# A change to a kernel

A Trainium2 kernel in raw Bass. Each change is traced through the code before it is run; then its result is given, and at the end why.

## The inputs

From the reference program:

~~~python
kernel_name = 'mk_gnn_preln_d1_gnn_r32_46c8c8'
_drawn_inputs = setup_inputs
def setup_inputs(seed: int=0):
    np.random.seed(seed)
    _w = jnp.asarray
    def _rec_inputs():
        import jax
        import jax.numpy as jnp
        _gk = jax.random.key(seed)
        x = -0.000202 + 1 * jax.random.normal(jax.random.fold_in(_gk, 1), (3125, 128), jnp.float32)
        _s = jax.random.randint(jax.random.fold_in(_gk, 2), (25000,), 0, 3125, jnp.int32)
        _d = jax.random.randint(jax.random.fold_in(_gk, 3), (25000,), 0, 3125, jnp.int32)
        _loop = jnp.arange(3125, dtype=jnp.int32)
        src = jnp.concatenate([_s, _d, _loop])
        dst = jnp.concatenate([_d, _s, _loop])
        _o = jnp.argsort(dst, stable=True)
        src = src[_o]
        dst = dst[_o]
        edge_type_32 = jax.random.randint(jax.random.fold_in(_gk, 12), (53125,), 0, 32, jnp.int32)
        edge_weight = jax.random.uniform(jax.random.fold_in(_gk, 13), (53125,), jnp.float32, 0.0, 1)
        return (x, src, dst, edge_type_32, edge_weight)
    x, src, dst, edge_type_32, edge_weight = _rec_inputs()
    def _L0_gnn_setup():
        import jax, jax.numpy as jnp
        import numpy as np
        import math
        N_NODES = 50000
        N_EDGES = 50000
        IN_CH = 128
        OUT_CH = 128
        N_REL = 32
        key = jax.random.key(seed)
        k1, k2, k3, k4, k5, k6 = jax.random.split(key, 6)
        x = jax.random.normal(k1, (N_NODES, IN_CH), dtype=jnp.float32)
        edge_index = jax.random.randint(k2, (2, N_EDGES), 0, N_NODES, dtype=jnp.int64)
        edge_type = jax.random.randint(k3, (N_EDGES,), 0, N_REL, dtype=jnp.int64)
        edge_norm = jax.random.uniform(k4, (N_EDGES,), dtype=jnp.float32)
        stdv = 1.0 / math.sqrt(IN_CH)
        weight_relation = jax.random.uniform(k5, (N_REL, IN_CH, OUT_CH), dtype=jnp.float32, minval=-stdv, maxval=stdv)
        root = jax.random.uniform(k6, (IN_CH, OUT_CH), dtype=jnp.float32, minval=-stdv, maxval=stdv)
        return {'x': x, 'weight_relation': weight_relation, 'root': root, 'edge_index': edge_index, 'edge_type': edge_type, 'edge_norm': edge_norm, 'dim': N_NODES}
    _L0_gnn_all = _L0_gnn_setup()
    _L0_gnn_in = {k: v for k, v in _L0_gnn_all.items() if k in ('weight_relation', 'root')}
    del _L0_gnn_all
    return {'x': x, 'src': src, 'dst': dst, 'edge_type_32': edge_type_32, 'edge_weight': edge_weight, 'L0_gnn_weight_relation': _L0_gnn_in['weight_relation'], 'L0_gnn_root': _L0_gnn_in['root']}
def setup_inputs(seed=0):
    import zlib
    import numpy as np
    out = dict(_drawn_inputs(seed))
    spreads = {}
    factors = {}
    for name, (base, spread) in spreads.items():
        noise = np.random.default_rng([zlib.crc32(name.encode()), seed]).standard_normal(out[name].shape)
        drawn = base * np.exp(spread * noise) if base else spread * noise
        out[name] = jnp.asarray(drawn.astype(out[name].dtype))
    for name, factor in factors.items():
        out[name] = (out[name] * factor).astype(out[name].dtype)
    return out
~~~

## The kernel

This version passes the check below.

~~~python
import math
import numpy as np
import concourse.bass as bass
from concourse import mybir
F32 = mybir.dt.float32
F32R = mybir.dt.float32r
I32 = mybir.dt.int32
U32 = mybir.dt.uint32
ALU = mybir.AluOpType
ACT = mybir.ActivationFunctionType
AX = mybir.AxisListType
P = 128
NODES, FEAT, RELS, EDGES = 3125, 128, 32, 53125
EPS = 1e-5
GROUPS = -(-NODES // P)
FULL_GROUPS, TAIL_NODES = NODES // P, NODES % P
COLS = -(-EDGES // P)
SLOTS = 512
IN_ROWS = COLS * P // SLOTS
FULL_IN_ROWS, TAIL_EDGES = EDGES // SLOTS, EDGES % SLOTS
FOUR, PART = 4, P // 4
BLK = IN_ROWS
assert IN_ROWS * SLOTS == COLS * P and IN_ROWS - FULL_IN_ROWS == 1
ROW_BITS = 17
SEG_ONE = 4096
assert NODES * RELS < 2 ** ROW_BITS and NODES < SEG_ONE
KEY_BASE = 0x40000000
SECOND_KEY = float(2 ** 65)
PAD_KEY = 1.7014118e38
SEG_TYPES = 12
FIRST_ROWS = NODES * SEG_TYPES
STEPS = ((0, 8), (8, 4), (12, 8), (20, 8), (28, 4))
STEP_TYPES = 8
BANK = 512
BANK_TYPES = BANK // FEAT
assert sum(n for _, n in STEPS) == RELS and all(n % BANK_TYPES == 0 for _, n in STEPS)
STAGE = 4
HBANK, HBANKS = 4, 4
BATCH = 4
BODY = 8
RING = 104
X_PARTS = 3
LAPS = COLS // RING
COPY_LAG, TURN_LAG, OUT_LAG = 2, 3, 5
SPARE = (7, 6)
LAP_BODIES = RING // BODY
assert COLS == LAPS * RING and RING % BODY == 0 and BODY == 2 * BATCH
MRING, SRING = 8, 4
assert BODY % MRING == 0
ACT_EVERY, ACT_AHEAD = 5, 3
FLAG_AT = 52
COPY_AHEAD = 2
SHARE = 3
MISS = 1e-6
def windows():
    n = COLS // FOUR
    k = np.arange(n + 1)
    ways = np.array([math.lgamma(n + 1) - math.lgamma(i + 1) - math.lgamma(n - i + 1) for i in k])
    shares = np.arange(1, 4096) / 4096
    at_most = []
    for q in shares:
        chances = np.ones(1)
        for rank in range(FOUR):
            p = sum(math.comb(FOUR, i) * q ** i * (1 - q) ** (FOUR - i) for i in range(rank + 1, FOUR + 1))
            chances = np.convolve(chances, np.exp(ways + k * math.log(p) + (n - k) * math.log(max(1 - p, 1e-300))))
        at_most.append(np.cumsum(chances))
    at_most = np.array(at_most)
    top = [float(shares[np.argmax(at_most[:, c] <= MISS)]) if at_most[-1, c] <= MISS else 1.0
           for c in range(COLS)]
    seam = SEG_TYPES / RELS
    def node(q):
        return NODES * (q / seam if q < seam else (1 - q) / (1 - seam))
    found = []
    for c in range(COLS):
        low, high = 1 - top[COLS - 1 - c], top[c]
        at = [node(low), node(high)] + ([float(NODES)] if low < seam < high else [])
        found.append((max(0, int(min(at))) // 2 * 2, min(NODES + 1, int(max(at)) // 2 * 2 + 2)))
    return found
def build(nc, x, src, dst, edge_type, edge_weight, w_rel, root, limits, out):
    table_rows = nc.dram_tensor("table", (NODES * RELS, FEAT), F32, kind="Internal").ap()
    first_rows = table_rows[0:FIRST_ROWS, :]
    first_table = first_rows.rearrange("(n r) f -> n (r f)", r=SEG_TYPES)
    second_table = table_rows[FIRST_ROWS:, :].rearrange("(n r) f -> n (r f)", r=RELS - SEG_TYPES)
    window = windows()
    units = [(t0, n, g) for t0, n in STEPS for g in range(GROUPS)]
    UNITS = len(units)
    FIRST_UNITS = GROUPS * sum(t0 < SEG_TYPES for t0, _ in STEPS)
    prods = [0]
    for _, n, _ in units:
        prods.append(prods[-1] + n // BANK_TYPES)
    WIDE = max(b - a for a, b in window)
    banks = [(b * BANK, min(GROUPS * P, (b + 1) * BANK)) for b in range(-(-GROUPS * P // BANK))]
    last_col = [max(c for c, (a, e) in enumerate(window) if a < hi and e > lo) for lo, hi in banks]
    done = sorted(range(len(banks)), key=lambda b: (last_col[b], -b))
    early_col = {u: i for i, u in enumerate(range(FLAG_AT + SHARE - 1, UNITS, SHARE))}
    EARLY = len(early_col)
    early_banks = [b for b in range(len(banks)) if b < HBANK]
    assert all(hi <= early_banks[-1] * BANK + BANK for _, hi in window[:EARLY])
    act_cols = list(range(EARLY + ACT_AHEAD, COLS, ACT_EVERY))
    dve_cols = [c for c in range(COLS) if c not in act_cols]
    from contextlib import ExitStack
    ctx = ExitStack()
    with ctx:
        def sb(name, shape, dt=F32):
            return ctx.enter_context(nc.sbuf_tensor(name, shape, dt))
        def sem(name):
            return ctx.enter_context(nc.semaphore(name))
        x_sb = sb("x_sb", [P, GROUPS, FEAT])
        iota = sb("iota", [P, GROUPS * P])
        ident = sb("ident", [P, P])
        w_hi = sb("w_hi", [P, RELS * FEAT], F32R)
        w_lo = sb("w_lo", [P, RELS * FEAT], F32R)
        root_hi = sb("root_hi", [P, FEAT], F32R)
        root_lo = sb("root_lo", [P, FEAT], F32R)
        hT_hi = sb("hT_hi", [P, GROUPS * P], F32R)
        hT_lo = sb("hT_lo", [P, GROUPS * P], F32R)
        stage = sb("stage", [P, STAGE, STEP_TYPES * FEAT])
        key = sb("key", [P, 2, SLOTS])
        wgt = sb("wgt", [P, SLOTS])
        swap = sb("swap", [P, 2, SLOTS // 2], I32)
        kept = sb("kept", [P, SLOTS // 2])
        row_idx = sb("row_idx", [P, COLS], U32)
        ring_idx = sb("ring_idx", [P, RING], U32)
        src_abs = sb("src_abs", [P, COLS])
        seg_s = sb("seg_s", [P, COLS])
        place = sb("place", [P, COLS])
        turned = sb("turned", [P, COLS])
        tmp_i = sb("tmp_i", [P, COLS], I32)
        limit = sb("limit", [P, 2, COLS])
        late = sb("late", [P, 2])
        late_i = sb("late_i", [1, 1], I32)
        outside = sb("outside", [P, 1])
        long_f = sb("long_f", [1, 1])
        long_i = sb("long_i", [1, 1], I32)
        stats = sb("stats", [P, GROUPS, 6])
        mean_var = sb("mean_var", [P, GROUPS, 2])
        dev = sb("dev", [P, GROUPS])
        rstd = sb("rstd", [P, GROUPS])
        shift = sb("shift", [P, GROUPS])
        m_hi = sb("m_hi", [P, MRING, FEAT], F32R)
        m_lo = sb("m_lo", [P, MRING, FEAT], F32R)
        sel = sb("sel", [P, SRING, WIDE], F32R)
        act_sel = w_hi[:, 0:2 * WIDE].rearrange("p (s c) -> p s c", c=WIDE)
        dist = stage[:, 2:4, :].rearrange("p s c -> p (s c)")
        one = sb("one", [P, 1])
        ring = sb("ring", [P, RING * FEAT])
        rows = ring[:, :].rearrange("p (s f) -> p s f", f=FEAT)
        w_raw = ring[:, 0:RELS * FEAT]
        h_raw = ring[:, 4096:4096 + GROUPS * P].rearrange("p (g f) -> p g f", f=FEAT)
        hT_raw = ring[:, 7296:7296 + GROUPS * P]
        e_all = ring[:, 10496:10496 + 5 * SLOTS]
        e_w = e_all[0:IN_ROWS, 0:SLOTS]
        e_stage = stage[0:IN_ROWS, :, :].rearrange("p s c -> p (s c)").bitcast(I32)
        e_int = e_stage[:, 0:3 * SLOTS].rearrange("p (a c) -> p a c", c=SLOTS)
        e_seg, e_turn, e_place = (e_all[0:IN_ROWS, (1 + i) * SLOTS:(2 + i) * SLOTS] for i in range(3))
        e_hi = e_stage[:, 3 * SLOTS:4 * SLOTS]
        e_low = e_stage[:, 4 * SLOTS:5 * SLOTS]
        four_key = e_stage[:, 5 * SLOTS:8 * SLOTS].bitcast(F32)
        half_w, four_w = e_all[0:IN_ROWS, SLOTS:2 * SLOTS], e_all[0:IN_ROWS, 2 * SLOTS:4 * SLOTS]
        root_raw = e_all[:, 4 * SLOTS:4 * SLOTS + FEAT]
        psum = ctx.enter_context(nc.psum_tensor("psum", [P, 8, 512], F32))
        acc = psum[:, :, :].rearrange("p b c -> p (b c)")
        const_ready = sem("const_ready")
        pads_ready = sem("pads_ready")
        edges_in = sem("edges_in")
        weights_in = sem("weights_in")
        x_in = [sem(f"x_in{k}") for k in range(X_PARTS)]
        limit_in = sem("limit_in")
        w_in = [sem(f"w_in{q}") for q in range(len(STEPS))]
        root_in = sem("root_in")
        key_step = sem("key_step")
        four_step = sem("four_step")
        edges_t = sem("edges_t")
        sort_in = sem("sort_in")
        sort_step = sem("sort_step")
        ln_step = sem("ln_step")
        dev_ready = sem("dev_ready")
        h_ready = sem("h_ready")
        h_t = sem("h_t")
        hT_copied = sem("hT_copied")
        hT_hi_ready = sem("hT_hi_ready")
        hT_lo_ready = sem("hT_lo_ready")
        w_hi_ready = sem("w_hi_ready")
        w_lo_ready = sem("w_lo_ready")
        root_ready = sem("root_ready")
        prod_ready = sem("prod_ready")
        prod_copied = sem("prod_copied")
        stored = [sem(f"stored{s}") for s in range(STAGE)]
        late_ready = sem("late_ready")
        decode = sem("decode")
        turn = sem("turn")
        late_seen = sem("late_seen")
        stat_step = sem("stat_step")
        check = sem("check")
        sel_ready = sem("sel_ready")
        dist_ready = sem("dist_ready")
        act_sel_ready = sem("act_sel_ready")
        pass_summed = sem("pass_summed")
        outside_t = sem("outside_t")
        long_ready = sem("long_ready")
        sums_copied = sem("sums_copied")
        sums_turned = sem("sums_turned")
        idx_ready = sem("idx_ready")
        gathered = [sem(f"gathered{k}") for k in range(2)]
        batch_begun = sem("batch_begun")
        hi_ready = sem("hi_ready")
        col_ready = sem("col_ready")
        col_summed = sem("col_summed")
        out_ready = sem("out_ready")
        out_stored = sem("out_stored")
        CHECKED = 4
        NSTEP = int(math.log2(SLOTS)) * (int(math.log2(SLOTS)) + 1) // 2
        SORT_OPS, FOUR_OPS = 6, 7
        block = ctx.enter_context(nc.Block())
        @block.sync
        def _(sp):
            sp.wait_ge(pads_ready, 3)
            for i, a in enumerate((src, dst, edge_type)):
                sp.dma_start(e_int[0:FULL_IN_ROWS, i, :],
                             a[0:FULL_IN_ROWS * SLOTS].rearrange("(p c) -> p c", c=SLOTS)).then_inc(edges_in, 16)
            per = FULL_GROUPS // X_PARTS
            sp.wait_ge(pads_ready, 4)
            for k in range(X_PARTS):
                sp.dma_start(x_sb[:, k * per:(k + 1) * per, :],
                             x[k * per * P:(k + 1) * per * P, :].rearrange("(g p) f -> p g f", p=P)).then_inc(x_in[k], 16)
            sp.dma_start(x_sb[0:TAIL_NODES, FULL_GROUPS, :], x[FULL_GROUPS * P:NODES, :]).then_inc(x_in[-1], 16)
            for q, (t0, n) in enumerate(STEPS):
                sp.dma_start(w_raw[:, t0 * FEAT:(t0 + n) * FEAT].rearrange("d (r o) -> d r o", o=FEAT),
                             w_rel[t0:t0 + n].rearrange("r d o -> d r o")).then_inc(w_in[q], 16)
            for u, (t0, n, g) in enumerate(units):
                nodes = slice(g * P, min((g + 1) * P, NODES))
                table, t0 = (first_table, t0) if t0 < SEG_TYPES else (second_table, t0 - SEG_TYPES)
                sp.wait_ge(prod_copied, prods[u + 1])
                sp.dma_start(table[nodes, t0 * FEAT:(t0 + n) * FEAT],
                             stage[0:nodes.stop - nodes.start, u % STAGE, 0:n * FEAT]).then_inc(stored[u % STAGE], 16)
            for k, b in enumerate(done):
                g = b * BANK // P
                sp.wait_ge(out_ready, k + 1)
                if g < FULL_GROUPS:
                    sp.dma_start(out[g * P:(g + 4) * P, :].rearrange("(g p) f -> p g f", p=P),
                                 x_sb[:, g:g + 4, :]).then_inc(out_stored, 16)
                else:
                    sp.dma_start(out[g * P:NODES, :], x_sb[0:TAIL_NODES, g, :]).then_inc(out_stored, 16)
            for s in range(STAGE):
                sp.wait_ge(stored[s], 16 * len(range(s, UNITS, STAGE)))
            sp.wait_ge(out_stored, 16 * len(banks))
        @block.gpsimd
        def _(pool):
            nc.gpsimd.memset(ident[:], 0.0).then_inc(const_ready, 1)
            pool.wait_ge(const_ready, 1)
            nc.gpsimd.affine_select(out=ident[:], in_=ident[:], compare_op=ALU.not_equal, fill=1.0, base=0,
                                    pattern=[[-1, P]], channel_multiplier=1).then_inc(const_ready, 1)
            nc.gpsimd.memset(key[:, :, COLS:SLOTS], PAD_KEY).then_inc(const_ready, 1)
            nc.gpsimd.memset(wgt[:, COLS:SLOTS], 0.0).then_inc(const_ready, 1)
            nc.gpsimd.iota(iota[:], pattern=[[1, GROUPS * P]], base=0, channel_multiplier=0,
                           allow_small_or_imprecise_dtypes=True).then_inc(const_ready, 1)
            nc.gpsimd.memset(one[:], 1.0).then_inc(const_ready, 1)
            def w_low(q):
                c = slice(STEPS[q][0] * FEAT, sum(STEPS[q]) * FEAT)
                pool.wait_ge(w_hi_ready, q + 1)
                nc.gpsimd.tensor_tensor(w_lo[:, c], w_raw[:, c], w_hi[:, c], ALU.subtract).then_inc(w_lo_ready, 1)
            w_low(0)
            pool.wait_ge(ln_step, 3)
            for g in range(GROUPS):
                nc.gpsimd.tensor_scalar(h_raw[:, g, :], x_sb[:, g, :], rstd[:, g:g + 1], shift[:, g:g + 1],
                                        ALU.mult, ALU.add).then_inc(h_ready, 1)
            for c in range(-(-GROUPS // 4)):
                pool.wait_ge(hT_hi_ready, c + 1)
                s = slice(c * 512, min(GROUPS * P, (c + 1) * 512))
                nc.gpsimd.tensor_tensor(hT_lo[:, s], hT_raw[:, s], hT_hi[:, s], ALU.subtract).then_inc(hT_lo_ready, 1)
            for q in range(1, len(STEPS)):
                w_low(q)
            pool.wait_ge(root_ready, 1)
            nc.gpsimd.tensor_tensor(root_lo[:], root_raw, root_hi[:], ALU.subtract).then_inc(root_ready, 1)
            pool.wait_ge(late_ready, 1)
            nc.gpsimd.partition_all_reduce(late[:, 1:2], late[:, 0:1], P, bass.bass_isa.ReduceOp.max).then_inc(late_seen, 1)
            pool.wait_ge(late_seen, 1)
            nc.gpsimd.tensor_copy(late_i[:], late[0:1, 1:2]).then_inc(late_seen, 1)
            pool.wait_ge(late_seen, 2)
            is_late = pool.value_load(late_i[0:1, 0:1], min_val=0, max_val=1)
            def table_stored(units):
                for s in range(STAGE):
                    pool.wait_ge(stored[s], 16 * len(range(s, units, STAGE)))
            table_stored(FIRST_UNITS)
            pool.wait_ge(idx_ready, 1)
            pool.wait_ge(w_lo_ready, len(STEPS))
            pool.wait_ge(root_ready, 2)
            pool.wait_ge(h_t, -(-GROUPS // 4))
            pool.wait_ge(hT_lo_ready, -(-GROUPS // 4))
            def gather(b0, from_rows=table_rows):
                for s in range(b0 * BATCH, (b0 + 1) * BATCH):
                    nc.gpsimd.indirect_dma_start(
                        out=rows[:, s, :], out_offset=None, in_=from_rows,
                        in_offset=bass.IndirectOffsetOnAxis(ap=ring_idx[:, s:s + 1], axis=0),
                    ).then_inc(gathered[b0 % 2], 16)
            PER_LAP = RING // BATCH
            def first_lap(b, from_rows):
                if b >= 2:
                    pool.wait_ge(gathered[b % 2], 16 * BATCH * (b // 2))
                gather(b, from_rows)
            with pool.If(is_late > 0):
                table_stored(UNITS)
                for b in range(PER_LAP):
                    first_lap(b, table_rows)
            with pool.Else():
                for b in range(PER_LAP):
                    first_lap(b, first_rows)
            table_stored(UNITS)
            with pool.Fori(1, LAPS) as lap:
                for b in range(PER_LAP):
                    if b % 2 == 0:
                        pool.wait_ge(idx_ready, (lap - 1) * (RING // BODY) + b // 2 + 2)
                    pool.wait_ge(gathered[b % 2], lap * (16 * BATCH * PER_LAP // 2) + 16 * BATCH * (b // 2))
                    pool.sem_inc(batch_begun, 1)
                    gather(b)
        @block.scalar
        def _(act):
            act.wait_ge(pads_ready, 3)
            for i, a in enumerate((src, dst, edge_type)):
                act.dma_start(e_int[FULL_IN_ROWS:IN_ROWS, i, 0:TAIL_EDGES],
                              a[FULL_IN_ROWS * SLOTS:EDGES].rearrange("(p c) -> p c", p=1)).then_inc(edges_in, 16)
            act.dma_start(e_w[0:FULL_IN_ROWS, :],
                          edge_weight[0:FULL_IN_ROWS * SLOTS].rearrange("(p c) -> p c", c=SLOTS)).then_inc(weights_in, 16)
            act.dma_start(e_w[FULL_IN_ROWS:IN_ROWS, 0:TAIL_EDGES],
                          edge_weight[FULL_IN_ROWS * SLOTS:EDGES].rearrange("(p c) -> p c", p=1)).then_inc(weights_in, 16)
            act.dma_start(root_raw, root).then_inc(root_in, 16)
            act.dma_start(limit[:], limits.partition_broadcast(P)).then_inc(limit_in, 16)
            def w_high(q):
                c = slice(STEPS[q][0] * FEAT, sum(STEPS[q]) * FEAT)
                act.wait_ge(w_in[q], 16)
                nc.scalar.activation(w_hi[:, c], w_raw[:, c], ACT.Copy).then_inc(w_hi_ready, 1)
            w_high(0)
            act.wait_ge(ln_step, 1)
            nc.scalar.activation(dev[:], rstd[:], ACT.Sqrt).then_inc(dev_ready, 1)
            for c in range(-(-GROUPS // 4)):
                s = slice(c * 512, min(GROUPS * P, (c + 1) * 512))
                n = s.stop - s.start
                act.wait_ge(h_t, c + 1)
                nc.scalar.activation(hT_raw[:, s], psum[:, c % 4, 0:n], ACT.Relu).then_inc(hT_copied, 1)
                nc.scalar.activation(hT_hi[:, s], psum[:, c % 4, 0:n], ACT.Relu).then_inc(hT_hi_ready, 1)
            act.wait_ge(edges_t, 2)
            def copy_unit(u):
                n = units[u][1]
                if u % 4 == 3 and u // 4 + 1 < len(STEPS):
                    w_high(u // 4 + 1)
                if u == 4 * len(STEPS) - 1:
                    act.wait_ge(root_in, 16)
                    nc.scalar.activation(root_hi[:], root_raw, ACT.Copy).then_inc(root_ready, 1)
                if u >= STAGE:
                    act.wait_ge(stored[u % STAGE], 16 * (u // STAGE))
                for k in range(n // BANK_TYPES):
                    act.wait_ge(prod_ready, prods[u] + k + 1)
                    nc.scalar.activation(stage[:, u % STAGE, k * BANK:(k + 1) * BANK],
                                         psum[:, HBANK + (prods[u] + k) % HBANKS, :], ACT.Copy).then_inc(prod_copied, 1)
            for u in range(FLAG_AT):
                copy_unit(u)
            def high(t, slot, u, first):
                if u % BATCH == 0:
                    act.wait_ge(gathered[u // BATCH], t * (16 // 2) + (16 * BATCH))
                if not (first and u < MRING):
                    act.wait_ge(col_summed, t + (u - MRING + 1))
                nc.scalar.activation(m_hi[:, u % MRING, :], ring[:, bass.ds((slot + u) * FEAT, FEAT)],
                                     ACT.Copy, scale=wgt[:, bass.ds(t + u, 1)]).then_inc(hi_ready, 1)
            def act_select(n):
                c = act_cols[n]
                lo, hi = window[c]
                if n >= 2:
                    act.wait_ge(col_summed, act_cols[n - 2] + 1)
                if n:
                    act.wait_ge(act_sel_ready, n)
                nc.scalar.activation(dist[:, 0:hi - lo], iota[:, lo:hi], ACT.Square, scale=-1.0,
                                     bias=src_abs[:, c:c + 1]).then_inc(dist_ready, 1)
                act.wait_ge(dist_ready, n + 1)
                nc.scalar.activation(act_sel[:, n % 2, 0:hi - lo], dist[:, 0:hi - lo], ACT.Relu, scale=-1.0,
                                     bias=one[:]).then_inc(act_sel_ready, 1)
            act.wait_ge(const_ready, 6)
            act.wait_ge(decode, 7)
            act.wait_ge(long_ready, 1)
            is_long = act.value_load(long_i[0:1, 0:1], min_val=0, max_val=1)
            with act.If(is_long > 0):
                for u in range(FLAG_AT, UNITS):
                    copy_unit(u)
                for u in range(BODY):
                    high(0, 0, u, True)
                for lap in range(LAPS):
                    with act.Fori(max(1, lap * LAP_BODIES), (lap + 1) * LAP_BODIES) as body:
                        for u in range(BODY):
                            high(body * BODY, (body - lap * LAP_BODIES) * BODY, u, False)
            with act.Else():
                def weigh(c):
                    t = c // BODY * BODY
                    high(t, t % RING, c % BODY, c < BODY)
                for u in range(FLAG_AT, UNITS):
                    copy_unit(u)
                    if u + COPY_AHEAD in early_col:
                        weigh(early_col[u + COPY_AHEAD])
                for k in (2, 3):
                    act.wait_ge(stored[k], 16 * len(range(k, UNITS, STAGE)))
                for c in range(EARLY, COLS):
                    weigh(c)
                    if c + ACT_AHEAD in act_cols:
                        act_select(act_cols.index(c + ACT_AHEAD))
        @block.tensor
        def _(pe):
            pe.wait_ge(const_ready, 2)
            def to_partitions(bank, edges):
                for b in range(COLS // BLK):
                    last = nc.tensor.transpose(psum[:, bank, b * BLK:(b + 1) * BLK],
                                               edges[:, b * P:(b + 1) * P], ident[0:IN_ROWS, 0:IN_ROWS])
                last.then_inc(edges_t, 1)
            pe.wait_ge(four_step, 3 * FOUR_OPS - 2)
            to_partitions(6, four_key)
            pe.wait_ge(four_step, 3 * FOUR_OPS)
            to_partitions(7, four_w)
            for c in range(-(-GROUPS // 4)):
                if c >= 4:
                    pe.wait_ge(hT_hi_ready, c - 3)
                for g in range(4 * c, min(GROUPS, 4 * c + 4)):
                    pe.wait_ge(h_ready, g + 1)
                    last = nc.tensor.transpose(psum[:, c % 4, (g % 4) * P:(g % 4 + 1) * P], h_raw[:, g, :], ident[:])
                last.then_inc(h_t, 1)
            pe.wait_ge(sort_in, 2)
            def make_unit(u):
                t0, types, g = units[u]
                pe.wait_ge(w_lo_ready, u // GROUPS + 1)
                pe.wait_ge(hT_lo_ready, g // 4 + 1)
                nodes = slice(g * P, (g + 1) * P)
                for k in range(types // BANK_TYPES):
                    n = prods[u] + k
                    if n >= HBANKS:
                        pe.wait_ge(prod_copied, n - HBANKS + 1)
                    cols = slice(t0 * FEAT + k * BANK, t0 * FEAT + (k + 1) * BANK)
                    bank = psum[:, HBANK + n % HBANKS, :]
                    nc.tensor.matmul(bank, hT_hi[:, nodes], w_hi[:, cols], start=True, stop=False)
                    nc.tensor.matmul(bank, hT_hi[:, nodes], w_lo[:, cols], start=False, stop=False)
                    nc.tensor.matmul(bank, hT_lo[:, nodes], w_hi[:, cols], start=False, stop=True).then_inc(prod_ready, 1)
            for u in range(FLAG_AT):
                make_unit(u)
            pe.wait_ge(check, CHECKED)
            nc.tensor.matmul(psum[0:1, 3, 0:P], outside[:], ident[:], start=True, stop=True).then_inc(outside_t, 1)
            pe.wait_ge(root_ready, 2)
            pe.wait_ge(long_ready, 1)
            def start_sums(some):
                for lo, hi in (banks[b] for b in some):
                    for k, (r, h) in enumerate(((root_hi, hT_hi), (root_lo, hT_hi), (root_hi, hT_lo))):
                        nc.tensor.matmul(acc[:, lo:hi], r[:], h[:, lo:hi], start=(k == 0), stop=False,
                                         skip_group_check=True)
            start_sums(early_banks)
            def start_late_sums():
                pe.wait_ge(prod_copied, prods[UNITS])
                start_sums([b for b in range(len(banks)) if b not in early_banks])
            def add(lo, hi, chosen, c):
                for part in (m_hi, m_lo):
                    for b_lo, b_hi in banks:
                        a, e = max(lo, b_lo), min(hi, b_hi)
                        if a < e:
                            last = nc.tensor.matmul(acc[:, a:e], part[:, c % MRING, :],
                                                    chosen[:, a - lo:e - lo],
                                                    start=False, stop=False, skip_group_check=True)
                return last
            def turn_bank(k):
                lo, hi = banks[done[k]]
                pe.wait_ge(sums_copied, k + 1)
                if k >= 2:
                    pe.wait_ge(out_ready, k - 1)
                for a in range(0, hi - lo, P):
                    last = nc.tensor.transpose(psum[:, SPARE[k % 2], a:a + P], stage[:, k % 2, a:a + P], ident[:])
                last.then_inc(sums_turned, 1)
            is_long = pe.value_load(long_i[0:1, 0:1], min_val=0, max_val=1)
            with pe.If(is_long > 0):
                for u in range(FLAG_AT, UNITS):
                    make_unit(u)
                start_late_sums()
                with pe.Fori(0, COLS // BODY) as body:
                    for u in range(BODY):
                        for p, (lo, hi) in enumerate(banks):
                            n = u * len(banks) + p
                            pe.wait_ge(sel_ready, body * (BODY * len(banks)) + (n + 1))
                            add(lo, hi, sel[:, n % SRING, :], u).then_inc(pass_summed, 1)
                        pe.sem_inc(col_summed, 1)
                for k in range(len(banks)):
                    turn_bank(k)
            with pe.Else():
                def sum_column(c):
                    if c in act_cols:
                        n = act_cols.index(c)
                        pe.wait_ge(act_sel_ready, n + 1)
                        chosen = act_sel[:, n % 2, :]
                    else:
                        chosen = sel[:, dve_cols.index(c) % SRING, :]
                    pe.wait_ge(col_ready, c + 1)
                    add(*window[c], chosen, c).then_inc(col_summed, 1)
                for u in range(FLAG_AT, UNITS):
                    make_unit(u)
                    if u in early_col:
                        sum_column(early_col[u])
                start_late_sums()
                k = 0
                for c in range(EARLY, COLS):
                    sum_column(c)
                    while k < len(banks) and last_col[done[k]] + TURN_LAG <= c:
                        turn_bank(k)
                        k += 1
                for k in range(k, len(banks)):
                    turn_bank(k)
        @block.vector
        def _(dve):
            nc.vector.memset(e_int[96:IN_ROWS, 0:2, TAIL_EDGES:SLOTS], 0).then_inc(pads_ready, 1)
            nc.vector.memset(e_int[96:IN_ROWS, 2, TAIL_EDGES:SLOTS], RELS - 1).then_inc(pads_ready, 1)
            nc.vector.memset(e_w[96:IN_ROWS, TAIL_EDGES:SLOTS], 0.0).then_inc(pads_ready, 1)
            nc.vector.memset(x_sb[:, FULL_GROUPS, :], 0.0).then_inc(pads_ready, 1)
            dve.wait_ge(edges_in, 16 * 6)
            e_src, e_dst, e_typ = (e_int[:, i, :] for i in range(3))
            nc.vector.tensor_scalar(e_seg, e_typ, float(SEG_TYPES), None, ALU.is_ge).then_inc(key_step, 1)
            nc.vector.tensor_scalar(e_turn, e_src, -2.0, float(NODES - 1), ALU.mult, ALU.add).then_inc(key_step, 1)
            nc.vector.scalar_tensor_tensor(e_low[:], e_dst, float(SEG_TYPES), e_typ, ALU.mult, ALU.add).then_inc(key_step, 1)
            nc.vector.tensor_scalar(e_place, e_dst, float(RELS - 2 * SEG_TYPES), float(FIRST_ROWS - SEG_TYPES),
                                    ALU.mult, ALU.add).then_inc(key_step, 1)
            dve.wait_ge(key_step, 4)
            nc.vector.tensor_tensor(e_place, e_place, e_seg, ALU.mult).then_inc(key_step, 1)
            dve.wait_ge(key_step, 5)
            nc.vector.tensor_tensor(e_low[:], e_low[:], e_place, ALU.add).then_inc(key_step, 1)
            nc.vector.scalar_tensor_tensor(e_turn, e_turn, float(SEG_ONE), e_seg, ALU.add, ALU.mult).then_inc(key_step, 1)
            dve.wait_ge(key_step, 7)
            nc.vector.tensor_tensor(e_hi[:], e_src, e_turn, ALU.add).then_inc(key_step, 1)
            dve.wait_ge(key_step, 8)
            nc.vector.tensor_scalar(e_hi[:], e_hi[:], ROW_BITS, KEY_BASE, ALU.logical_shift_left,
                                    ALU.bitwise_or).then_inc(key_step, 1)
            dve.wait_ge(key_step, 9)
            nc.vector.tensor_tensor(e_hi[:], e_hi[:], e_low[:], ALU.bitwise_or).then_inc(key_step, 1)
            dve.wait_ge(key_step, 10)
            dve.wait_ge(weights_in, 32)
            in_key, in_w = e_hi.bitcast(F32), e_w
            def outer_inner(v, c):
                v = v[:, 0:SLOTS].rearrange("p (i u c) -> p i u c", u=4, c=c)
                return v[:, :, 0:4:3, :], v[:, :, 1:3, :]
            def in_two(v, c):
                v = v[:, 0:SLOTS].rearrange("p (i j h c) -> p i j h c", i=2, h=2, c=c)
                return v[:, :, :, 0, :], v[:, :, :, 1, :]
            def exchanged(v):
                lower = v[:, 0:18 * PART].rearrange("p (i u c) -> p i u c", u=9, c=PART)
                upper = v[:, PART:15 * PART].rearrange("p (i u c) -> p i u c", u=7, c=PART)
                return lower[:, :, 0:7:2, :], upper[:, :, 0:7:2, :]
            steps = (
                (outer_inner(in_key, PART), outer_inner(four_key, PART), outer_inner(in_w, PART), outer_inner(half_w, PART)),
                (in_two(four_key, 2 * PART), outer_inner(in_key, 2 * PART), in_two(half_w, 2 * PART), outer_inner(in_w, 2 * PART)),
                (in_two(in_key, PART), exchanged(four_key), in_two(in_w, PART), exchanged(four_w)))
            for i, ((ka, kb), (na, nb), (wa, wb), (va, vb)) in enumerate(steps):
                did = FOUR_OPS * i
                sw = swap[0:IN_ROWS, i % 2, :].rearrange("p (i u c) -> p i u c", i=ka.shape[1], c=ka.shape[3])
                if i:
                    dve.wait_ge(four_step, did)
                nc.vector.tensor_tensor(sw, ka, kb, ALU.is_gt).then_inc(four_step, 1)
                nc.vector.tensor_copy(va, wa).then_inc(four_step, 1)
                nc.vector.tensor_copy(vb, wb).then_inc(four_step, 1)
                nc.vector.tensor_tensor(na, ka, kb, ALU.min).then_inc(four_step, 1)
                nc.vector.tensor_tensor(nb, ka, kb, ALU.max).then_inc(four_step, 1)
                dve.wait_ge(four_step, did + 2)
                nc.vector.copy_predicated(va, sw, wb).then_inc(four_step, 1)
                dve.wait_ge(four_step, did + 3)
                nc.vector.copy_predicated(vb, sw, wa).then_inc(four_step, 1)
            for g in range(GROUPS):
                k = min(g * X_PARTS // FULL_GROUPS, X_PARTS - 1)
                dve.wait_ge(x_in[k], 32 if k == X_PARTS - 1 else 16)
                nc.vector.bn_stats(stats[:, g, :], x_sb[:, g, :]).then_inc(stat_step, 1)
            for g in range(GROUPS):
                dve.wait_ge(stat_step, g + 1)
                last = nc.vector.bn_aggr(mean_var[:, g, :], stats[:, g, :])
            last.then_inc(stat_step, 1)
            dve.wait_ge(stat_step, GROUPS + 1)
            nc.vector.tensor_scalar(rstd[:], mean_var[:, :, 1], EPS, None, ALU.add).then_inc(ln_step, 1)
            dve.wait_ge(const_ready, 4)
            dve.wait_ge(edges_t, 1)
            nc.vector.tensor_copy(key[:, 0, 0:COLS], psum[:, 6, 0:COLS]).then_inc(sort_in, 1)
            dve.wait_ge(edges_t, 2)
            nc.vector.tensor_copy(wgt[:, 0:COLS], psum[:, 7, 0:COLS]).then_inc(sort_in, 1)
            dve.wait_ge(dev_ready, 1)
            nc.vector.reciprocal(rstd[:], dev[:]).then_inc(ln_step, 1)
            dve.wait_ge(ln_step, 2)
            nc.vector.scalar_tensor_tensor(shift[:], mean_var[:, :, 0], -1.0, rstd[:], ALU.mult,
                                           ALU.mult).then_inc(ln_step, 1)
            dve.wait_ge(sort_in, 2)
            step = 0
            for m in range(1, int(math.log2(SLOTS)) + 1):
                for d in range(m - 1, -1, -1):
                    h = 2 ** d
                    mirror = d == m - 1
                    now, new = key[:, step % 2, :], key[:, (step + 1) % 2, :]
                    width = COLS if COLS % (2 * h) == 0 else SLOTS
                    def halves(v):
                        v = v[:, 0:width].rearrange("p (b c) -> p b c", c=2 * h)
                        return v[:, :, 0:h], (v[:, :, 2 * h - 1:h - 1:-1] if mirror else v[:, :, h:2 * h])
                    (ka, kb), (na, nb), (wa, wb) = halves(now), halves(new), halves(wgt[:, :])
                    sw = swap[:, step % 2, 0:width // 2].rearrange("p (b c) -> p b c", c=h)
                    kp = kept[:, 0:width // 2].rearrange("p (b c) -> p b c", c=h)
                    did = SORT_OPS * step
                    if step:
                        dve.wait_ge(sort_step, did - 1)
                    nc.vector.tensor_tensor(sw, ka, kb, ALU.is_gt).then_inc(sort_step, 1)
                    if step:
                        dve.wait_ge(sort_step, did)
                    nc.vector.tensor_copy(kp, wa).then_inc(sort_step, 1)
                    nc.vector.tensor_tensor(na, ka, kb, ALU.min).then_inc(sort_step, 1)
                    dve.wait_ge(sort_step, did + 2)
                    nc.vector.copy_predicated(wa, sw, wb).then_inc(sort_step, 1)
                    nc.vector.tensor_tensor(nb, ka, kb, ALU.max).then_inc(sort_step, 1)
                    dve.wait_ge(sort_step, did + 4)
                    nc.vector.copy_predicated(wb, sw, kp).then_inc(sort_step, 1)
                    step += 1
            assert step == NSTEP
            dve.wait_ge(sort_step, SORT_OPS * NSTEP)
            final = key[:, NSTEP % 2, 0:COLS]
            nc.vector.tensor_scalar(late[:, 0:1], final[:, RING - 1:RING], SECOND_KEY, None,
                                    ALU.is_ge).then_inc(late_ready, 1)
            ubits, bits = final.bitcast(U32), final.bitcast(I32)
            nc.vector.tensor_scalar(ring_idx[:], ubits[:, 0:RING], 2 ** ROW_BITS - 1, None,
                                    ALU.bitwise_and).then_inc(idx_ready, 1)
            nc.vector.tensor_scalar(row_idx[:], ubits, 2 ** ROW_BITS - 1, None, ALU.bitwise_and).then_inc(decode, 1)
            nc.vector.tensor_scalar(tmp_i[:], bits, ROW_BITS, 2 * SEG_ONE - 1, ALU.logical_shift_right,
                                    ALU.bitwise_and).then_inc(decode, 1)
            dve.wait_ge(decode, 2)
            nc.vector.tensor_scalar(seg_s[:], tmp_i[:], float(SEG_ONE), None, ALU.is_ge).then_inc(decode, 1)
            dve.wait_ge(decode, 3)
            nc.vector.scalar_tensor_tensor(place[:], seg_s[:], -float(SEG_ONE), tmp_i[:], ALU.mult,
                                           ALU.add).then_inc(decode, 1)
            dve.wait_ge(decode, 4)
            nc.vector.tensor_scalar(turned[:], place[:], -2.0, float(NODES - 1), ALU.mult, ALU.add).then_inc(decode, 1)
            dve.wait_ge(decode, 5)
            nc.vector.tensor_tensor(turned[:], turned[:], seg_s[:], ALU.mult).then_inc(decode, 1)
            dve.wait_ge(decode, 6)
            nc.vector.tensor_tensor(src_abs[:], turned[:], place[:], ALU.add).then_inc(decode, 1)
            dve.wait_ge(decode, 7)
            dve.wait_ge(limit_in, 16)
            nc.vector.tensor_tensor(turned[:], limit[:, 0, :], src_abs[:], ALU.subtract).then_inc(check, 1)
            nc.vector.tensor_tensor(place[:], src_abs[:], limit[:, 1, :], ALU.subtract).then_inc(check, 1)
            dve.wait_ge(check, 2)
            nc.vector.tensor_tensor(turned[:], turned[:], place[:], ALU.max).then_inc(check, 1)
            dve.wait_ge(check, 3)
            nc.vector.tensor_reduce(outside[:], turned[:], AX.X, ALU.max).then_inc(check, 1)
            def low(t, slot, u):
                dve.wait_ge(hi_ready, t + (u + 1))
                if u % BATCH == 0:
                    dve.wait_ge(gathered[u // BATCH], t * (16 // 2) + (16 * BATCH))
                nc.vector.scalar_tensor_tensor(
                    m_lo[:, u % MRING, :], ring[:, bass.ds((slot + u) * FEAT, FEAT)],
                    wgt[:, bass.ds(t + u, 1)], m_hi[:, u % MRING, :], ALU.mult, ALU.subtract).then_inc(col_ready, 1)
            def select(c, slot, lo, hi):
                return nc.vector.tensor_scalar(sel[:, slot, 0:hi - lo], iota[:, lo:hi],
                                               src_abs[:, bass.ds(c, 1)], None, ALU.is_equal)
            def next_rows(t, slot):
                nc.vector.tensor_copy(ring_idx[:, bass.ds(slot, BODY)],
                                      row_idx[:, bass.ds(t + RING, BODY)]).then_inc(idx_ready, 1)
            def copy_bank(k):
                lo, hi = banks[done[k]]
                dve.wait_ge(col_summed, last_col[done[k]] + 1)
                if k < 2:
                    dve.wait_ge(stored[k], 16 * len(range(k, UNITS, STAGE)))
                else:
                    dve.wait_ge(sums_turned, k - 1)
                nc.vector.tensor_copy(stage[:, k % 2, 0:hi - lo], acc[:, lo:hi]).then_inc(sums_copied, 1)
            def out_bank(k):
                lo, hi = banks[done[k]]
                dve.wait_ge(sums_turned, k + 1)
                xs = x_sb[:, lo // P:hi // P, :].rearrange("p g f -> p (g f)")
                nc.vector.tensor_tensor(xs, psum[:, SPARE[k % 2], 0:hi - lo], xs, ALU.add).then_inc(out_ready, 1)
            dve.wait_ge(outside_t, 1)
            nc.vector.tensor_reduce(long_f[:], psum[0:1, 3, 0:P], AX.X, ALU.max).then_inc(check, 1)
            dve.wait_ge(check, CHECKED + 1)
            nc.vector.tensor_scalar(long_i[:], long_f[:], 0.0, None, ALU.is_gt).then_inc(long_ready, 1)
            dve.wait_ge(long_ready, 1)
            is_long = dve.value_load(long_i[0:1, 0:1], min_val=0, max_val=1)
            with dve.If(is_long > 0):
                for lap in range(LAPS):
                    start = lap * LAP_BODIES
                    def long_body(body, first):
                        t, slot = body * BODY, (body - lap * LAP_BODIES) * BODY
                        for u in range(BODY):
                            low(t, slot, u)
                            for p, (lo, hi) in enumerate(banks):
                                n = u * len(banks) + p
                                if not (first and n < SRING):
                                    dve.wait_ge(pass_summed, body * (BODY * len(banks)) + (n - SRING + 1))
                                select(t + u, n % SRING, lo, hi).then_inc(sel_ready, 1)
                        if lap < LAPS - 1:
                            next_rows(t, slot)
                    if lap == 0:
                        long_body(0, True)
                        start = 1
                    with dve.Fori(start, (lap + 1) * LAP_BODIES) as body:
                        long_body(body, False)
                for k in range(len(banks)):
                    copy_bank(k)
                    out_bank(k)
            with dve.Else():
                copied = turned_out = 0
                for c, (lo, hi) in enumerate(window):
                    if c in dve_cols:
                        n = dve_cols.index(c)
                        if n >= SRING:
                            dve.wait_ge(col_summed, dve_cols[n - SRING] + 1)
                        select(c, n % SRING, lo, hi).then_inc(sel_ready, 1)
                    low(c // BODY * BODY, c // BODY * BODY % RING, c % BODY)
                    if c % BODY == BODY - 1 and c < COLS - RING:
                        next_rows(c - BODY + 1, (c - BODY + 1) % RING)
                    if copied < len(banks) and last_col[done[copied]] + COPY_LAG <= c:
                        copy_bank(copied)
                        copied += 1
                    if turned_out < copied and last_col[done[turned_out]] + OUT_LAG <= c:
                        out_bank(turned_out)
                        turned_out += 1
                for k in range(turned_out, len(banks)):
                    if k >= copied:
                        copy_bank(k)
                    out_bank(k)
_INS = ["x", "src", "dst", "edge_type_32", "edge_weight", "L0_gnn_weight_relation", "L0_gnn_root"]
def kernel(**inputs):
    import concourse.bacc as bacc
    from concourse.bass_utils import run_bass_kernel_spmd as run
    nc = bacc.Bacc("TRN2", target_bir_lowering=False, num_devices=1)
    arrays, args = {}, []
    for name in _INS:
        a = np.ascontiguousarray(inputs[name])
        arrays[f"in_{name}"] = a
        args.append(nc.dram_tensor(f"in_{name}", a.shape, mybir.dt.from_np(a.dtype), kind="ExternalInput").ap())
    arrays["limits"] = np.array([[lo for lo, _ in windows()], [hi - 1 for _, hi in windows()]], np.float32)
    args.append(nc.dram_tensor("limits", arrays["limits"].shape, F32, kind="ExternalInput").ap())
    out = nc.dram_tensor("out_0", (NODES, FEAT), F32, kind="ExternalOutput").ap()
    build(nc, *args, out)
    return run(nc, [arrays], core_ids=[0]).results[0]["out_0"]
~~~

## The check

Each version is built for the chip and then run in the instruction-level simulator with its race detector on. The run must end, and the outputs must be finite and agree with the reference within bounds. A version can fail by a data race, a semaphore race, a deadlock, NaN or inf, wrong values, a read of memory that it has not written, or a refusal by the build. The simulator fills memory that was never written with NaN and refuses most reads of bytes that still belong to an earlier tile.

## Change 1, to the kernel above

~~~diff
--- before.py
+++ after.py
@@ -48,9 +48,9 @@
 MRING, SRING = 8, 4
 assert BODY % MRING == 0
 ACT_EVERY, ACT_AHEAD = 5, 3
-FLAG_AT = 52
+FLAG_AT = 57
 COPY_AHEAD = 2
-SHARE = 3
+SHARE = 2
 MISS = 1e-6
 def windows():
     n = COLS // FOUR
@@ -92,7 +92,7 @@
     banks = [(b * BANK, min(GROUPS * P, (b + 1) * BANK)) for b in range(-(-GROUPS * P // BANK))]
     last_col = [max(c for c, (a, e) in enumerate(window) if a < hi and e > lo) for lo, hi in banks]
     done = sorted(range(len(banks)), key=lambda b: (last_col[b], -b))
-    early_col = {u: i for i, u in enumerate(range(FLAG_AT + SHARE - 1, UNITS, SHARE))}
+    early_col = {u: i for i, u in enumerate(range(FLAG_AT + COPY_AHEAD, UNITS, SHARE))}
     EARLY = len(early_col)
     early_banks = [b for b in range(len(banks)) if b < HBANK]
     assert all(hi <= early_banks[-1] * BANK + BANK for _, hi in window[:EARLY])
~~~

### Trace

1. Hunk 1: `FLAG_AT` 52 to 57 moves the branch point in the unit loops of ACT and PE; `SHARE` 3 to 2 changes how often an early column follows a unit. Hunk 2: `early_col` starts at `FLAG_AT + COPY_AHEAD`. Derived: `EARLY`, `act_cols`, `dve_cols`. Touched: PSUM banks 0-7, `stage`, `m_hi`, `m_lo`, `sel`, `act_sel`, and `prod_*`, `col_*`, `gathered`, `stored`.

2. Numbers. GROUPS=25, UNITS=125, COLS=416. Before: `range(54,125,3)`, 24 columns. After: `range(59,125,2)` = 59, 61, ..., 123, 33 columns (0..32). `act_cols` goes from 27, 32, ..., 412 to 36, 41, ..., 411.

3. Is every early column both weighed and summed? ACT runs u=57..124 and tests `u + COPY_AHEAD in early_col`: u=57 gives 59 (column 0), u=121 gives 123 (column 32). PE sums column 0 after unit 59 and column 32 after 123. Both tails start at `range(EARLY, COLS)`, column 33. No column is lost or doubled. The old start with SHARE=2 would have been 58, which ACT would miss; the new start avoids that.

4. Does the assertion on `window[:EARLY]` still hold? It needs hi <= 2048. For column 32 a plain binomial bound with n=416 and miss 1e-6 (about 4.75 sigma) gives share about 0.162: 67.4 - 4.75*7.5 is near 32. The node is 3125*0.162/0.375, about 1350. The four-way presort narrows this. The assertion holds, and early adds stay in banks 0-3 while products use banks 4-7.

5. Can ACT and PE block each other in the interleave? Column c belongs to unit u=59+2c. ACT weighs it after copying unit u-2. `high` waits `col_summed >= c-7`, namely column c-8, summed after unit u-16. PE makes unit u before needing column c, and its `prod_copied` waits refer to products four back, at most four units. At column 0 ACT copies 57, weighs, then copies 58 and 59; PE may stop after 59 until `col_ready` 1, which needs only the weighing. At column 32 the same distances hold. No cycle.

6. DVE: `select` waits for `dve_cols[n - 4] + 1`; for early columns that is c-4, summed after unit u-8. `low` waits `hi_ready` c+1, issued by ACT. It closes likewise.

7. Do gathers arrive without needing later units? Pool waits `table_stored(FIRST_UNITS)`, FIRST_UNITS=50, all copied before unit 57. Columns 0..32 use batches 0..8 of lap 0, chained only on `gathered`. If `is_late`, Pool needs all units; column 103 in the second segment would have a node near 3124, outside its window (high share below 0.375), so `is_long` is set and ACT copies all units before weighing. This branch is safe too.

8. Flag path: PE makes 57 units, then waits `check`. DVE's sort and check need `edges_t`, `limit_in` and the norm inputs, none from units 52..56. ACT reaches `long_ready` after 57 copies. `outside_t` uses bank 3, and `long_ready` precedes `start_sums`. `w_high` and the root copy end at u=15 and u=19, below 57.

9. Does `act_sel`, aliasing `w_hi[:, 0:2*WIDE]`, get written while products read it? The first `act_select` follows `weigh(33)` as 33+3=36 is in `act_cols`. ACT has by then waited `prod_ready` for unit 124, whose increment sits on the last matmul; the Trainium skill's TensorE page says matmuls complete in program order. `dist` in stage slots 2 and 3 follows the full `stored[2]`, `stored[3]` waits. Slot reuse waits for `act_cols[n-2]+1`, ten columns earlier, seven behind the weighed column. Safe.

10. Late banks: `start_late_sums` waits all of `prod_copied`, then opens banks 4-6 before column 33. The skill's PSUM page says `first_mm` clears the whole bank, so it must precede the adds; by step 4 no early add touched these banks. `last_col` and the lags are unchanged, all last columns lie well past 32, and `copy_bank` and `turn_bank` keep their order. The last act column 411 is selected at 408.

11. Ring reuse: `next_rows` for columns 0-31 runs earlier relative to units, but lap 1 still sits behind `table_stored(UNITS)` and `idx_ready`, following both reads of the slot. Lap 0 indices are overwritten only after `gathered`.

12. No fault is found. The riskiest access is the nine extra early accumulations beside live products; the window assertion keeps them in separate banks. The forecast is a pass.

Verdict before the run: it passes the check (chance of passing: 95 in 100).

### Result

The version passed the check.

## Why change 1 passed

A near version read memory that it had not written, or went out of bounds:

~~~text
RuntimeError: Attempt to read data for sbuf tensor m_hi (id: 38) accessed memory that's uninitialized
~~~

From that version to this one:

~~~diff
--- before.py
+++ after.py
@@ -93,5 +93,5 @@
     last_col = [max(c for c, (a, e) in enumerate(window) if a < hi and e > lo) for lo, hi in banks]
     done = sorted(range(len(banks)), key=lambda b: (last_col[b], -b))
-    early_col = {u: i for i, u in enumerate(range(FLAG_AT + SHARE - 1, UNITS, SHARE))}
+    early_col = {u: i for i, u in enumerate(range(FLAG_AT + COPY_AHEAD, UNITS, SHARE))}
     EARLY = len(early_col)
     early_banks = [b for b in range(len(banks)) if b < HBANK]
~~~

The riskiest place is the pairing of two loops. PE sums a column after every unit in `early_col`. ACT weighs it two units ahead, under `if u + COPY_AHEAD in early_col`, in a loop that starts at `FLAG_AT`. The first unit that ACT can match is 57 + 2 = 59, so no key may be smaller. `range(FLAG_AT + COPY_AHEAD, UNITS, SHARE)` starts at exactly 59. Columns 0 to 32 are then weighed after units 57 to 121 and summed after units 59 to 123.

In the near version the start is `FLAG_AT + SHARE - 1`. With these constants that is 58 (the constants are inferred from the one-line diff). ACT never weighs column 0, and its first weighing is column 1, into `m_hi` slot 1. That weighing raises `hi_ready` to 1, which satisfies DVE's wait in `low` for column 0. DVE then likely makes the uninitialized read of `m_hi` that the message names, since slot 0 has no writer yet. The message does not name the reading instruction.

In the passing kernel before the change, `SHARE - 1` and `COPY_AHEAD` were both 2, which hid the dependence. The rule comes from the code: each early key must be at least `FLAG_AT + COPY_AHEAD`.

On a chip. No chip run of this version is shown, and a pass in the simulator leaves that open.

The trace in hindsight. The forecast was right. Step 3 decided it: it matched ACT's first weighing to key 59 and named the start of 58 "which ACT would miss", which is the near version's fault. The recounts agree: 33 early columns, act columns 36 to 411, nine extra columns. 

Step 7 rests on a guess: "would have a node near 3124" suits these inputs, but the code does not force it for another edge list, so the late-but-not-long case is not run. Step 4 estimates the window bound; the printed assertion held at build, which settles that doubt. The pass also shows, for these inputs in the simulator, no deadlock in the interleave of step 5.

To carry over. When a change alters the spacing or start of a schedule map that one engine reads at `u` and another at `u + COPY_AHEAD`, check that the first key lies within reach of the looking-ahead loop's first trip. Also check whether a cumulative semaphore would let a later item's increment stand in for a skipped one.
